# Group-normalised per-channel GELU MLP layers and a binarised 3x3 convolution

A Trainium2 kernel in raw Bass, and a series of changes to it. Each change is traced through the code, then its result is given.

The kernel transposes the input into `XT`, runs a residual MLP for each of eight channels, applies a 3x3 convolution with sign weights, and runs two more MLP layers. Each fp32 matmul operand that needs it is split into a high and a low `F32R` part: ScalarE makes the high part and VectorE the remainder. The tensor engine multiplies the parts into PSUM banks, ScalarE applies GELU, VectorE adds bias and residual, GpSimd raises variances to the power -0.5, and the sync engine issues the DMAs. The first four input transposes go to the four `ROT` banks and the other twelve share the bank `TR`. Each engine runs its own program, and counted semaphores order every use of a shared buffer or bank.

## The inputs

The reference program's inputs, by name, type and shape:

~~~text
x: float32 [2, 8, 256, 256]
L0_conv_w1: float32 [8, 256, 1024]
L0_conv_b1: float32 [8, 1024]
L0_conv_w2: float32 [8, 1024, 256]
L0_conv_b2: float32 [8, 256]
L1_conv_weight: float32 [8, 8, 3, 3]
L1_conv_bias: float32 [8]
L2_conv_w1: float32 [8, 256, 1024]
L2_conv_b1: float32 [8, 1024]
L2_conv_w2: float32 [8, 1024, 256]
L2_conv_b2: float32 [8, 256]
L3_conv_w1: float32 [8, 256, 1024]
L3_conv_b1: float32 [8, 1024]
L3_conv_w2: float32 [8, 1024, 256]
L3_conv_b2: float32 [8, 256]
~~~

## The kernel

This version passes the check below.

~~~python
from contextlib import ExitStack
import concourse.bass as bass
import concourse.mybir as mybir
F32 = mybir.dt.float32
F32R = mybir.dt.float32r
ALU = mybir.AluOpType
ACT = mybir.ActivationFunctionType
AX = mybir.AxisListType
B, C, N, D, H = 2, 8, 256, 256, 1024
PART = 128
DC = D // PART
NC = N // PART
TOK = B * N
HT = H // PART
NPAIR = C // 2
LAYERS = 3
BCOLS = C * HT + C * DC
GN_EPS = 1e-5
RING = 4
KS = 3
ROWS = PART // C
OUTR = ROWS - (KS - 1)
NBLK = -(-D // OUTR)
LASTROW = D + 2 - ROWS
NP = N + 2
DP = D + 2
TILES = -(-NBLK // 2)
CRING = 3
STORED = [-(-PART // OUTR), NBLK - 1, NBLK]
def pieces_back():
    pieces = []
    for k in range(NBLK):
        d, end = OUTR * k, min(OUTR * (k + 1), D)
        j = d - LASTROW + 1 if k == NBLK - 1 else 1
        while d < end:
            c = d // PART
            n = min(end, (c + 1) * PART) - d
            if pieces and n == OUTR and pieces[-1][3] == OUTR and pieces[-1][4] == c:
                k0, blocks, j0, nj, c, p0 = pieces.pop()
                pieces.append((k0, blocks + 1, j0, nj, c, p0))
            else:
                pieces.append((k, 1, j, n, c, d % PART))
            d, j = d + n, j + n
    return pieces
HALVED = (C - 1, C)
def units(E):
    return 2 * HT if isinstance(E, int) and E in HALVED else HT
def slots(E, layer=None):
    return HT * (E + sum(E > h for h in HALVED)) if isinstance(E, int) else HT * E + (2 * HT if layer else 0)
def evicts(E, layer=None):
    return DC * (E + sum(E > h for h in HALVED)) if isinstance(E, int) else DC * E + (2 * DC if layer else 0)
ONE_BATCH = {7: 0, 8: 1, 9: 0, 10: 1}
def batches(J):
    return (ONE_BATCH[J],) if isinstance(J, int) and J in ONE_BATCH else tuple(range(B))
def jobs_weighed(J, late):
    return B * J - sum(J > j for j in ONE_BATCH) if isinstance(J, int) else B * J - (len(ONE_BATCH) if late else 0)
USUAL = dict(sums=0, aggregate=1, mean=3, deviate=3, variance=5, eps=6, scale=7)
def jobs_of(P, ee, f):
    if not isinstance(P, int):
        if f == 0:
            return [(2 * P + ee, USUAL, 2 * P - 2 if ee else 2 * P + 2, P - 1 if ee else NPAIR)]
        return [] if ee else [(P + 7, USUAL, 2 * (P - NPAIR * f) + 2, NPAIR)]
    E = 2 * P + ee
    if E == 0:
        return [(1, dict(sums=4, aggregate=5, mean=6, deviate=6, variance=7), 2, NPAIR)]
    if E == 1:
        return [(1, dict(eps=0, scale=1), 2, NPAIR)]
    if E == 7:
        return [(6, USUAL, 4, 2),
                (7, dict(sums=10, aggregate=11, mean=12, deviate=12, variance=13, eps=13, scale=14), 6, 3)]
    if E == 8:
        return [(10, dict(sums=4, aggregate=4, mean=6, deviate=6, variance=7, eps=7, scale=7), 0, NPAIR),
                (11, dict(sums=9, aggregate=10, mean=11, deviate=11, variance=12, eps=13, scale=15), 2, NPAIR)]
    if P >= 5 and ee == 0 and P + 1 < LAYERS * NPAIR:
        return [(P + 7, USUAL, (2 * P + 2) % C, NPAIR)]
    return []
def job_for(P, f):
    if isinstance(P, int):
        return {0: 0, 1: 1, 2: 2, 3: 4, 4: 10}.get(P, P + 6)
    return P if f == 0 else P + 6
def known(value):
    return value if isinstance(value, int) else -1
def norms_of(P, ee, f):
    E = 2 * P + ee
    if isinstance(P, int) and E in HALVED:
        return {} if E == C - 1 else {7: (E, 1, 10), 10: (E + 1, 0, 9), 12: (E + 1, 1, 10)}
    if isinstance(P, int) and E == LAYERS * C - 1:
        return {}
    if ee and f == 0 and not isinstance(P, int):
        J = 2 * P
    else:
        J = job_for(P + 1 if ee else P, f)
    return {2: (E + 1, 0, J), 4: (E + 1, 1, J)}
def split_at(P, ee, t):
    E = 2 * P + ee
    if isinstance(P, int):
        if E == LAYERS * C - 1:
            return None
        if E == C:
            return t - 4 if 4 <= t < 12 else None
    return t if t < HT else None
def build(nc, x, w1, b1, w2, b2, cw, cb, out):
    x1_dram = nc.dram_tensor("x1_scratch", (C, DP, TOK), F32, kind="Internal").ap()
    x2_dram = nc.dram_tensor("x2_scratch", (B, NBLK, ROWS, C, N), F32, kind="Internal").ap()
    with ExitStack() as ctx:
        def sb(name, shape, dt=F32, where=ctx):
            return where.enter_context(nc.sbuf_tensor(name, shape, dt))
        def bank(name):
            return ctx.enter_context(nc.psum_tensor(name, [PART, 512], F32))
        def sem(name):
            return ctx.enter_context(nc.semaphore(name))
        XT = sb("XT", [PART, DC, B, C, N])
        with ExitStack() as use:
            W1raw = sb("W1raw", [PART, DC, H], F32, use)
            W2raw = sb("W2raw", [PART, HT, D], F32, use)
        with ExitStack() as use:
            Ch = sb("Ch", [PART, CRING, 2, NP], F32R, use)
            Cl = sb("Cl", [PART, CRING, 2, NP], F32R, use)
        sb("W_region", [PART, DC * H + HT * D])
        W1h = sb("W1h", [PART, 2, DC, H], F32R)
        W1l = sb("W1l", [PART, 2, DC, H], F32R)
        W2h = sb("W2h", [PART, 2, HT, D], F32R)
        W2l = sb("W2l", [PART, 2, HT, D], F32R)
        XN = sb("XN", [PART, B, DC, N])
        Xh = sb("Xh", [PART, 2, DC, B, N], F32R)
        Xl = sb("Xl", [PART, 2, DC, B, N], F32R)
        ident = sb("ident", [PART, PART])
        ones_mean = sb("ones_mean", [PART, PART])
        half = sb("half", [PART, B])
        bias_rows = sb("bias_rows", [BCOLS, LAYERS, PART])
        BT = sb("BT", [PART, LAYERS * BCOLS])
        BN = sb("BN", [PART, B, 2, 6])
        MV = sb("MV", [PART, B, 2])
        MEAN = sb("MEAN", [PART, B])
        DM = sb("DM", [PART, B])
        Q = sb("Q", [PART, B])
        VE = sb("VE", [PART, B])
        RS = sb("RS", [PART, B])
        ST = sb("ST", [PART, NPAIR + 1, 2 * B])
        CST = sb("CST", [PART, 2 * B])
        conv_rep = sb("conv_rep", [PART, C, KS * KS])
        conv_out = sb("conv_out", [PART, C * KS * KS])
        conv_bias = sb("conv_bias", [PART, 1])
        conv_mean = sb("conv_mean", [PART, 1])
        conv_abs = sb("conv_abs", [PART, C * KS * KS])
        conv_sum = sb("conv_sum", [PART, 1])
        conv_neg = sb("conv_neg", [PART, C, KS * KS])
        conv_sign = sb("conv_sign", [PART, C, KS * KS])
        diag = sb("diag", [PART, KS, C, ROWS])
        mask = sb("mask", [PART, KS, ROWS])
        band_tap = sb("band_tap", [PART, KS, C, ROWS])
        band_sum = sb("band_sum", [PART, C, ROWS])
        BAND = sb("BAND", [PART, KS, C, ROWS], F32R)
        CN = sb("CN", [PART, 2, 2, NP])
        with ExitStack() as use:
            NAT = sb("NAT", [PART, NPAIR, B, 2, NC, D], F32, use)
        with ExitStack() as use:
            XFIN = sb("XFIN", [PART, 2, DC, B, N], F32, use)
            OUTT = sb("OUTT", [PART, B, NC, D], F32, use)
        XC = sb("XC", [PART, B, NBLK, NP])
        HR = sb("HR", [PART, 2, TOK])
        Hh = sb("Hh", [PART, RING, TOK], F32R)
        Hl = sb("Hl", [PART, RING, TOK], F32R)
        G1 = [bank(f"G1_{i}") for i in range(2)]
        ACC = [[bank(f"ACC_{i}_{m}") for m in range(DC)] for i in range(2)]
        STAT = bank("STAT")
        TR = bank("TR")
        ROT = [ACC[1][0], ACC[1][1], ACC[0][0], ACC[0][1]]
        x_in = [sem(f"x_in{g}") for g in range(NPAIR)]
        w1_in, w2_in, bias_in, conv_in = sem("w1_in"), sem("w2_in"), sem("bias_in"), sem("conv_in")
        consts, diag_zero = sem("consts"), sem("diag_zero")
        in_tr, in_evac_act, in_evac_dve = sem("in_tr"), sem("in_evac_act"), sem("in_evac_dve")
        bias_tr, bias_t = sem("bias_tr"), sem("bias_t")
        bn_done, mv_done, mean_mm, dm_done = sem("bn_done"), sem("mv_done"), sem("mean_mm"), sem("dm_done")
        q_done, var_mm, ve_done, rs_done, st_done = (sem("q_done"), sem("var_mm"), sem("ve_done"), sem("rs_done"),
                                                     sem("st_done"))
        whi, wlo = sem("whi"), sem("wlo")
        xn_done, xhi, xlo = sem("xn_done"), sem("xhi"), sem("xlo")
        g1_done, gelu_done, hhi, hlo, g2_done = (sem("g1_done"), sem("gelu_done"), sem("hhi"), sem("hlo"),
                                                 sem("g2_done"))
        evicted = sem("evicted")
        prep = sem("prep")
        x1_out, xc_in = sem("x1_out"), sem("xc_in")
        x1_last = [sem(f"x1_last{b}") for b in range(B)]
        xc_last = [sem(f"xc_last{b}") for b in range(B)]
        cst_done, pads = sem("cst_done"), sem("pads")
        cn_done, chi, clo, conv_mm, cscaled, cadded = (sem("cn_done"), sem("chi"), sem("clo"), sem("conv_mm"),
                                                       sem("cscaled"), sem("cadded"))
        x2_out = [[sem(f"x2_out{b}_{n}") for n in range(len(STORED))] for b in range(B)]
        x2_in = [sem(f"x2_in{b}") for b in range(B)]
        out_tr, out_evac = sem("out_tr"), sem("out_evac")
        out_st = [sem(f"out_st{b}") for b in range(B)]
        block = ctx.enter_context(nc.Block())
        def wait(eng, s, value):
            if not isinstance(value, int) or value > 0:
                eng.wait_ge(s, value)
        def acc(E, ee, b):
            return ACC[(ee + b) % 2]
        def batch_of(E, t):
            return t // HT if units(E) > HT else None
        def width(b):
            return TOK if b is None else N
        @block.sync
        def _(sp):
            def load_x(g):
                for b in range(B):
                    sp.dma_start(NAT[:, g, b], x[b, 2 * g:2 * g + 2].rearrange("e (c p) d -> p e c d", p=PART)
                                 ).then_inc(x_in[g], 16)
            def load_w1(f, e, E):
                wait(sp, wlo, 8 * E - 4)
                sp.dma_start(W1raw[:], w1[f][e].rearrange("(c p) h -> p c h", p=PART)).then_inc(w1_in, 16)
            def load_w2(f, e, E):
                wait(sp, wlo, 8 * E)
                sp.dma_start(W2raw[:], w2[f][e].rearrange("(t p) d -> p t d", p=PART)).then_inc(w2_in, 16)
            load_x(0)
            load_w1(0, 0, 0)
            for f in range(LAYERS):
                sp.dma_start(bias_rows[0:C * HT, f, :], b1[f].rearrange("e (t p) -> (e t) p", p=PART)
                             ).then_inc(bias_in, 16)
                sp.dma_start(bias_rows[C * HT:BCOLS, f, :], b2[f].rearrange("e (c p) -> (e c) p", p=PART)
                             ).then_inc(bias_in, 16)
            load_w2(0, 0, 0)
            load_x(1)
            load_w1(0, 1, 1)
            for i in range(C):
                sp.dma_start(conv_rep[i * ROWS:(i + 1) * ROWS], cw[:, i].rearrange("o a b -> o (a b)").unsqueeze(0)
                             .broadcast_to([ROWS, C, KS * KS])).then_inc(conv_in, 16)
            sp.dma_start(conv_out[:], cw.rearrange("o i a b -> o (i a b)").unsqueeze(1)
                         .broadcast_to([C, ROWS, C * KS * KS])).then_inc(conv_in, 16)
            sp.dma_start(conv_bias[:], cb.unsqueeze(1).unsqueeze(2).broadcast_to([C, ROWS, 1])
                         ).then_inc(conv_in, 16)
            load_x(2)
            load_w2(0, 1, 1)
            load_x(3)
            def store_x1(e, bs, done):
                sp.wait_ge(evicted, evicts(e + 1) - (DC if bs == (0,) else 0))
                cols = slice(bs[0] * N, (bs[-1] + 1) * N)
                rows = x1_dram[e, :, cols].rearrange("r (b n) -> r b n", n=N)
                for i, b in enumerate(bs):
                    sp.dma_start(rows[1:D + 1, i].rearrange("(c p) n -> p c n", p=PART), XT[:, :, b, e]
                                 ).then_inc(done, 16)
                sp.dma_start(rows[0:1], XT[0:1, 0, bs[0]:bs[-1] + 1, e]).then_inc(done, 16)
                sp.dma_start(rows[D + 1:DP], XT[PART - 1:PART, DC - 1, bs[0]:bs[-1] + 1, e]).then_inc(done, 16)
            def load_xc(e, bs, stored, value, done):
                if e == 0:
                    sp.wait_ge(in_tr, B * C)
                sp.wait_ge(stored, value)
                lo, mid, hi = e * ROWS, e * ROWS + OUTR, (e + 1) * ROWS
                last = NBLK - 1
                for b in bs:
                    rows = x1_dram[e, :, b * N:(b + 1) * N]
                    sp.dma_start(XC[lo:mid, b, 0:last, 1:N + 1],
                                 rows[0:OUTR * last].rearrange("(k j) n -> j k n", j=OUTR)).then_inc(done, 16)
                    sp.dma_start(XC[mid:hi, b, 0:last - 1, 1:N + 1],
                                 rows[OUTR:OUTR * last].rearrange("(k j) n -> j k n", j=OUTR)[0:KS - 1]
                                 ).then_inc(done, 16)
                    sp.dma_start(XC[mid:hi, b, last - 1, 1:N + 1], rows[OUTR * last:OUTR * last + KS - 1]
                                 ).then_inc(done, 16)
                    sp.dma_start(XC[lo:hi, b, last, 1:N + 1], rows[LASTROW:DP]).then_inc(done, 16)
            for E in range(2, C + 1):
                f, e = divmod(E, C)
                if E >= 3:
                    store_x1(E - 3, (0, 1), x1_out)
                load_w1(f, e, E)
                if E >= 3:
                    load_xc(E - 3, (0, 1), x1_out, 64 * (E - 2), xc_in)
                load_w2(f, e, E)
            store_x1(C - 2, (0, 1), x1_out)
            load_xc(C - 2, (0, 1), x1_out, 64 * (C - 1), xc_in)
            for b in range(B):
                store_x1(C - 1, (b,), x1_last[b])
                load_xc(C - 1, (b,), x1_last[b], 48, xc_last[b])
            def read_x2(b, n):
                sp.wait_ge(x2_out[b][n], 16 * (STORED[n] - (STORED[n - 1] if n else 0)))
                for k, blocks, j, nj, c, p0 in pieces_back():
                    if k < STORED[n] and (n == 0 or k >= STORED[n - 1]):
                        sp.dma_start(XT[p0:p0 + blocks * nj, c, b],
                                     x2_dram[b, k:k + blocks, j:j + nj].rearrange("k j o n -> k j (o n)")
                                     ).then_inc(x2_in[b], 16)
            for b in range(B):
                for i in range(TILES):
                    sp.wait_ge(cadded, b * TILES + i + 1)
                    for k in range(2 * i, min(2 * i + 2, NBLK)):
                        n = sum(k >= end for end in STORED)
                        sp.dma_start(x2_dram[b, k].rearrange("j o n -> o j n"), XC[:, b, k, 1:N + 1]
                                     ).then_inc(x2_out[b][n], 16)
                    if i == STORED[0] // 2 + 2:
                        read_x2(b, 0)
                for n in range(1, len(STORED)):
                    read_x2(b, n)
            load_w1(1, 1, C + 1)
            load_w2(1, 1, C + 1)
            with sp.Fori(2, C) as e:
                load_w1(1, e, C + e)
                load_w2(1, e, C + e)
            def store_out(e, b, n):
                wait(sp, out_evac, 2 * n - 1 + b)
                sp.dma_start(out[b, e].rearrange("(c p) d -> p c d", p=PART), OUTT[:, b]).then_inc(out_st[b], 16)
            with sp.Fori(0, 3) as e:
                load_w1(2, e, 2 * C + e)
                load_w2(2, e, 2 * C + e)
            with sp.Fori(3, C) as e:
                load_w1(2, e, 2 * C + e)
                store_out(e - 3, 0, e - 2)
                load_w2(2, e, 2 * C + e)
                store_out(e - 3, 1, e - 2)
            for e in range(C - 3, C):
                for b in range(B):
                    store_out(e, b, e + 1)
            for b in range(B):
                sp.wait_ge(out_st[b], 16 * C)
        @block.gpsimd
        def _(pool):
            nc.gpsimd.memset(ident[:], 0.0).then_inc(diag_zero, 1)
            nc.gpsimd.memset(ones_mean[:], 1.0 / PART).then_inc(consts, 1)
            nc.gpsimd.memset(half[:], -0.5).then_inc(consts, 1)
            nc.gpsimd.memset(diag[:], 0.0).then_inc(diag_zero, 1)
            pool.wait_ge(diag_zero, 1)
            nc.gpsimd.affine_select(out=ident[:], in_=ident[:], compare_op=ALU.not_equal, fill=1.0, base=0,
                                    pattern=[[-1, PART]], channel_multiplier=1).then_inc(consts, 1)
            pool.wait_ge(diag_zero, 2)
            for kw in range(KS):
                nc.gpsimd.affine_select(out=diag[:, kw], in_=diag[:, kw], compare_op=ALU.not_equal, fill=1.0,
                                        base=1 - kw, pattern=[[-ROWS, C], [-1, ROWS]], channel_multiplier=1
                                        ).then_inc(consts, 1)
            def rstd(J, bs=slice(0, B)):
                wait(pool, ve_done, J + 1)
                nc.gpsimd.tensor_tensor(RS[:, bs], VE[:, bs], half[:, bs], ALU.pow).then_inc(rs_done, 1)
            def normalise_tile(q):
                b, i = divmod(q, TILES)
                own = slice(2 * i, min(2 * i + 2, NBLK))
                wait(pool, clo, q - 1)
                nc.gpsimd.tensor_scalar(CN[:, q % 2, 0:own.stop - own.start], XC[:, b, own], CST[:, b:b + 1],
                                        CST[:, B + b:B + b + 1], ALU.mult, ALU.add).then_inc(cn_done, 1)
            with pool.Fori(0, 7) as J:
                rstd(J)
            rstd(7, slice(0, 1))
            for q in range(B * TILES):
                if q % TILES == 0:
                    pool.wait_ge(cst_done, NPAIR + q // TILES)
                    pool.wait_ge(pads, 2 + 2 * (q // TILES))
                normalise_tile(q)
                if q == 7:
                    rstd(8, slice(1, 2))
                if q == 19:
                    rstd(9, slice(0, 1))
            rstd(10, slice(1, 2))
            with pool.Fori(11, 3 + 4 * NPAIR - 1) as J:
                rstd(J)
        @block.scalar
        def _(act):
            def x_evac(i):
                e, b = divmod(i, B)
                act.wait_ge(in_tr, i + 1)
                src = ROT[i] if i < 4 else TR
                nc.scalar.activation(XT[:, :, b, e], src[:].rearrange("p (c n) -> p c n", c=DC), ACT.Copy
                                     ).then_inc(in_evac_act, 1)
            def w_hi(E, par, k, layer):
                if k < 4:
                    wait(act, w1_in, 16 * (E + 1))
                    wait(act, g1_done, slots(E - 1, layer))
                    c, hh = divmod(k, 2)
                    at = slice(hh * 512, hh * 512 + 512)
                    dst, src = W1h[:, par, c, at], W1raw[:, c, at]
                else:
                    wait(act, w2_in, 16 * (E + 1))
                    wait(act, g2_done, slots(E - 1, layer))
                    at = slice(2 * (k - 4), 2 * (k - 4) + 2)
                    dst, src = W2h[:, par, at], W2raw[:, at]
                nc.scalar.activation(dst, src, ACT.Copy).then_inc(whi, 1)
            def norm(E, par, e, b, J, layer):
                wait(act, st_done, J + 1)
                wait(act, xlo, 2 * E + b - 1)
                at = XT[:, :, b, e] if isinstance(e, int) else XT[:, :, b, bass.ds(e, 1)]
                nc.scalar.activation(XN[:, b], at, ACT.Identity, bias=ST[:, NPAIR, B + b:B + b + 1],
                                     scale=ST[:, NPAIR, b:b + 1]).then_inc(xn_done, 1)
                wait(act, xn_done, 2 * E + b + 1)
                wait(act, g1_done, slots(E - 1, layer))
                nc.scalar.activation(Xh[:, par, :, b], XN[:, b], ACT.Copy).then_inc(xhi, 1)
            def gelu(E, t, func, col, layer):
                s, n = slots(E, layer) + t, width(batch_of(E, t))
                wait(act, g1_done, s + 1)
                wait(act, hlo, s - 1)
                nc.scalar.activation(HR[:, t % 2, 0:n], G1[t % 2][:, 0:n], func, bias=BT[:, bass.ds(col, 1)]
                                     ).then_inc(gelu_done, 1)
                wait(act, gelu_done, s + 1)
                wait(act, g2_done, s - RING + 1)
                nc.scalar.activation(Hh[:, t % RING, 0:n], HR[:, t % 2, 0:n], ACT.Copy).then_inc(hhi, 1)
            def out_evac_step(E, b):
                n = E - 2 * C
                wait(act, out_tr, 2 * n + b + 1)
                wait(act, out_st[b], 16 * n)
                nc.scalar.activation(OUTT[:, b].rearrange("p c d -> p (c d)"), TR[:], ACT.Copy
                                     ).then_inc(out_evac, 1)
            def pair(P, f, func):
                for ee in range(2):
                    E, e = 2 * P + ee, 2 * (P - NPAIR * f) + ee
                    norms = norms_of(P, ee, f)
                    for t in range(units(E)):
                        gelu(E, t, func, BCOLS * f + HT * e + t % HT, f)
                        k = split_at(P, ee, t)
                        if k is not None:
                            w_hi(E + 1, 1 - ee, k, f)
                        if t in norms:
                            En, b, J = norms[t]
                            en = En % C if isinstance(En, int) else e + 1
                            norm(En, En % 2 if isinstance(En, int) else 1 - ee, en, b, J, f)
                        if known(E) == 0 and t in (0, 2):
                            x_evac(4 + t)
                        if known(E) == 1 and t % 2 == 0:
                            x_evac(8 + t)
                        if f == 2 and t in (5, 7):
                            if not isinstance(P, int) or E > 2 * C:
                                out_evac_step(E - 1, (t - 5) // 2)
            for i in (0, 2):
                x_evac(i)
            for k in range(4):
                w_hi(0, 0, k, 0)
            for b in range(B):
                norm(0, 0, 0, b, 0, 0)
            for k in range(4, 8):
                w_hi(0, 0, k, 0)
            act.wait_ge(bias_t, 1)
            pair(0, 0, ACT.Gelu_apprx_tanh)
            with act.Fori(1, 3) as P:
                pair(P, 0, ACT.Gelu_apprx_tanh)
            pair(3, 0, ACT.Gelu_apprx_tanh)
            act.wait_ge(prep, 4 + KS)
            act.wait_ge(wlo, 8 * (C + 1))
            for q in range(B * TILES + 2):
                if q < B * TILES:
                    w = 1 if q % TILES == TILES - 1 else 2
                    wait(act, cn_done, q + 1)
                    wait(act, conv_mm, q - CRING + 1)
                    nc.scalar.activation(Ch[:, q % CRING, 0:w], CN[:, q % 2, 0:w], ACT.Copy).then_inc(chi, 1)
                if q >= 2:
                    w = N if (q - 2) % TILES == TILES - 1 else 2 * N
                    wait(act, conv_mm, q - 1)
                    bank_q = ROT[(q - 2) % 4][:, 0:w]
                    nc.scalar.activation(bank_q, bank_q, ACT.Identity, bias=conv_bias[:, 0:1],
                                         scale=conv_mean[:, 0:1]).then_inc(cscaled, 1)
                if q == 20:
                    norm(C, 0, 0, 0, 9, 1)
            pair(4, 1, ACT.Gelu_apprx_tanh)
            with act.Fori(5, 7) as P:
                pair(P, 1, ACT.Gelu_apprx_tanh)
            pair(7, 1, ACT.Gelu_apprx_tanh)
            pair(8, 2, ACT.Gelu)
            with act.Fori(9, 11) as P:
                pair(P, 2, ACT.Gelu)
            pair(11, 2, ACT.Gelu)
            for b in range(B):
                out_evac_step(3 * C - 1, b)
        @block.vector
        def _(dve):
            def x_evac(i):
                e, b = divmod(i, B)
                dve.wait_ge(in_tr, i + 1)
                src = ROT[i] if i < 4 else TR
                nc.vector.tensor_copy(XT[:, :, b, e], src[:].rearrange("p (c n) -> p c n", c=DC)
                                      ).then_inc(in_evac_dve, 1)
            def sums(J, e):
                for b in batches(J):
                    for i in range(2):
                        at = XT[:, :, b, e + i] if isinstance(e, int) else XT[:, :, b, bass.ds(e + i, 1)]
                        nc.vector.bn_stats(BN[:, b, i], at).then_inc(bn_done, 1)
            def sums_done(J, late=False):
                wait(dve, bn_done, 2 * (jobs_weighed(J, late) + len(batches(J))))
            def aggregate(J):
                for b in batches(J):
                    nc.vector.bn_aggr(MV[:, b], BN[:, b].rearrange("p i s -> p (i s)")).then_inc(mv_done, 1)
            def deviate(J):
                bs = batches(J)
                own = slice(bs[0], bs[-1] + 1)
                wait(dve, mean_mm, J + 1)
                nc.vector.tensor_copy(MEAN[:, own], STAT[:, own])
                nc.vector.tensor_tensor(DM[:, own], MV[:, own, 0], STAT[:, own], ALU.subtract).then_inc(dm_done, 1)
                wait(dve, dm_done, J + 1)
                for b in bs:
                    nc.vector.scalar_tensor_tensor(Q[:, b:b + 1], DM[:, b:b + 1], DM[:, b:b + 1], MV[:, b, 1:2],
                                                   ALU.mult, ALU.add).then_inc(q_done, 1)
            def add_eps(J):
                bs = batches(J)
                wait(dve, var_mm, J + 1)
                nc.vector.tensor_scalar(VE[:, bs[0]:bs[-1] + 1], STAT[:, B + bs[0]:B + bs[-1] + 1], GN_EPS, None,
                                        ALU.add).then_inc(ve_done, 1)
            def scale_shift(J, slot):
                bs = batches(J)
                own = slice(bs[0], bs[-1] + 1)
                wait(dve, rs_done, J + 1)
                at = slice(slot, slot + 1) if isinstance(slot, int) else bass.ds(slot, 1)
                nc.vector.tensor_copy(ST[:, at, own], RS[:, own].unsqueeze(1))
                nc.vector.scalar_tensor_tensor(ST[:, at, B + bs[0]:B + bs[-1] + 1], MEAN[:, own].unsqueeze(1), -1.0,
                                               RS[:, own].unsqueeze(1), ALU.mult, ALU.mult).then_inc(st_done, 1)
            def w_lo(E, par, k):
                wait(dve, whi, 8 * E + k + 1)
                if k < 4:
                    c, hh = divmod(k, 2)
                    at = slice(hh * 512, hh * 512 + 512)
                    dst, src, high = W1l[:, par, c, at], W1raw[:, c, at], W1h[:, par, c, at]
                else:
                    at = slice(2 * (k - 4), 2 * (k - 4) + 2)
                    dst, src, high = W2l[:, par, at], W2raw[:, at], W2h[:, par, at]
                nc.vector.tensor_tensor(dst, src, high.bitcast(F32), ALU.subtract).then_inc(wlo, 1)
            def x_lo(E, par, b):
                wait(dve, xhi, 2 * E + b + 1)
                nc.vector.tensor_tensor(Xl[:, par, :, b], XN[:, b], Xh[:, par, :, b].bitcast(F32), ALU.subtract
                                        ).then_inc(xlo, 1)
            def h_lo(E, t, layer):
                n = width(batch_of(E, t))
                wait(dve, hhi, slots(E, layer) + t + 1)
                nc.vector.tensor_tensor(Hl[:, t % RING, 0:n], HR[:, t % 2, 0:n],
                                        Hh[:, t % RING, 0:n].bitcast(F32), ALU.subtract).then_inc(hlo, 1)
            def evict(E, par, e, f, b=None):
                wait(dve, g2_done, slots(E, f) + (HT if b is None else (b + 1) * HT))
                if f == 2:
                    wait(dve, out_tr, 2 * (E - 2 * C) - 2)
                n = width(b)
                for m in range(DC):
                    bs = slice(0, B) if b is None else slice(b, b + 1)
                    at = XT[:, m, bs, e] if isinstance(e, int) else XT[:, m, bs, bass.ds(e, 1)]
                    dst = XFIN[:, par, m] if f == 2 else at
                    nc.vector.scalar_tensor_tensor(
                        dst, acc(E, par, b or 0)[m][:, 0:n].rearrange("p (b n) -> p b n", n=N),
                        BT[:, bass.ds(BCOLS * f + C * HT + DC * e + m, 1)],
                        at, ALU.add, ALU.add).then_inc(evicted, 1)
            def to_partitions(g, b):
                own = slice(g * PART // NPAIR, (g + 1) * PART // NPAIR)
                cols = slice(0, 2 * B) if b is None else slice(b, 2 * B, B)
                nc.vector.tensor_copy(CST[own, cols], ST[own, g, cols]).then_inc(cst_done, 1)
            def double_edges(b):
                dve.wait_ge(xc_in, 16 * 8 * (C - 1))
                dve.wait_ge(xc_last[b], 16 * 4)
                nc.vector.tensor_copy(XC[:, b, :, 0:1], XC[:, b, :, 1:2]).then_inc(pads, 1)
                nc.vector.tensor_copy(XC[:, b, :, NP - 1:NP], XC[:, b, :, N:N + 1]).then_inc(pads, 1)
            def pair(P, f):
                for ee in range(2):
                    E, e = 2 * P + ee, 2 * (P - NPAIR * f) + ee
                    jobs, norms = jobs_of(P, ee, f), norms_of(P, ee, f)
                    for t in range(units(E)):
                        for J, steps, src, slot in jobs:
                            if steps.get("aggregate") == t and steps["sums"] != t:
                                sums_done(J, f > 0)
                        if t == 2 and not (known(E) in (0, C)):
                            if known(E) == 2 * C:
                                evict(E - 1, 1 - ee, C - 1, 1)
                            elif known(E) == C + 1:
                                evict(C, 0, 0, 1, 1)
                            else:
                                evict(E - 1, 1 - ee, e - 1, f)
                        if t == HT + 2:
                            evict(E, ee, e, f, 0)
                        h_lo(E, t, f)
                        k = split_at(P, ee, t)
                        if k is not None:
                            w_lo(E + 1, 1 - ee, k)
                        for J, steps, src, slot in jobs:
                            if steps.get("sums") == t:
                                if known(E) == 0:
                                    dve.wait_ge(in_evac_act, 4)
                                    dve.wait_ge(in_evac_dve, 4)
                                if known(E) == C:
                                    dve.wait_ge(x2_in[1], 16 * len(pieces_back()))
                                if known(J) == 7:
                                    dve.wait_ge(evicted, evicts(C) - DC)
                                elif f == 0 and ee:
                                    wait(dve, evicted, evicts(2 * P, 0))
                                elif known(P) == 7 or f == 2:
                                    wait(dve, evicted, evicts(2 * P - 4, 1))
                                sums(J, src)
                            if steps.get("aggregate") == t:
                                if steps["sums"] == t:
                                    sums_done(J, f > 0)
                                aggregate(J)
                            if steps.get("deviate") == t:
                                deviate(J)
                            if steps.get("eps") == t:
                                add_eps(J)
                            if steps.get("scale") == t:
                                if not (f == 0 and ee and known(E) != 1) and known(J) != 10:
                                    wait(dve, xn_done, 2 * (2 * P + 1) + 2)
                                scale_shift(J, slot)
                        if t in norms:
                            En, b, J = norms[t]
                            x_lo(En, En % 2 if isinstance(En, int) else 1 - ee, b)
                        if known(E) == 0 and t in (1, 3):
                            x_evac(4 + t)
                        if known(E) == 1 and t % 2 == 1:
                            x_evac(8 + t)
                        if known(E) == C - 1 and t == HT:
                            dve.wait_ge(st_done, 7)
                            for g in range(NPAIR - 1):
                                to_partitions(g, None)
                        if known(E) == C - 1 and t == 14:
                            dve.wait_ge(st_done, 8)
                            to_partitions(NPAIR - 1, 0)
            for i in (1, 3):
                x_evac(i)
            dve.wait_ge(in_evac_act, 2)
            dve.wait_ge(in_evac_dve, 2)
            sums(0, 0)
            sums_done(0)
            aggregate(0)
            deviate(0)
            add_eps(0)
            scale_shift(0, NPAIR)
            for k in range(4):
                w_lo(0, 0, k)
            for b in range(B):
                x_lo(0, 0, b)
            dve.wait_ge(bias_tr, LAYERS)
            nc.vector.tensor_copy(BT[:], TR[:, 0:LAYERS * BCOLS]).then_inc(bias_t, 1)
            for k in range(4, 8):
                w_lo(0, 0, k)
            dve.wait_ge(bias_t, 1)
            pair(0, 0)
            dve.wait_ge(conv_in, 16 * (C + 2))
            dve.wait_ge(consts, 3 + KS)
            nc.vector.tensor_scalar(conv_neg[:], conv_rep[:], 0.0, None, ALU.is_lt).then_inc(prep, 1)
            nc.vector.scalar_tensor_tensor(conv_abs[:], conv_out[:], -1.0, conv_out[:], ALU.mult, ALU.max,
                                           accum_out=conv_sum[:]).then_inc(prep, 1)
            for kw in range(KS):
                nc.vector.tensor_reduce(mask[:, kw], diag[:, kw].rearrange("p c j -> p j c"), AX.X, ALU.add
                                        ).then_inc(prep, 1)
            dve.wait_ge(prep, 2 + KS)
            nc.vector.scalar_tensor_tensor(conv_sign[:], conv_rep[:], 0.0, conv_neg[:], ALU.is_gt, ALU.subtract
                                           ).then_inc(prep, 1)
            nc.vector.tensor_scalar(conv_mean[:], conv_sum[:], 1.0 / (C * KS * KS), None, ALU.mult).then_inc(prep, 1)
            dve.wait_ge(prep, 4 + KS)
            done = 4 + KS
            sign = conv_sign[:].rearrange("p o (a b) -> p a o b", a=KS)
            for kh in range(KS):
                for kw in range(KS):
                    nc.vector.tensor_tensor(band_tap[:, kw],
                                            sign[:, kh, :, kw:kw + 1].broadcast_to([PART, C, ROWS]),
                                            mask[:, kw:kw + 1, :].broadcast_to([PART, C, ROWS]), ALU.mult
                                            ).then_inc(prep, 1)
                done += KS
                dve.wait_ge(prep, done)
                nc.vector.tensor_tensor(band_sum[:], band_tap[:, 0], band_tap[:, 1], ALU.add).then_inc(prep, 1)
                done += 1
                dve.wait_ge(prep, done)
                nc.vector.tensor_tensor(BAND[:, kh], band_sum[:], band_tap[:, 2], ALU.add).then_inc(prep, 1)
                done += 1
                dve.wait_ge(prep, done)
            dve.wait_ge(in_evac_act, B * C // 2)
            dve.wait_ge(in_evac_dve, B * C // 2)
            with dve.Fori(1, 3) as P:
                pair(P, 0)
            pair(3, 0)
            double_edges(0)
            for q in range(B * TILES + 2):
                if q < B * TILES:
                    w = 1 if q % TILES == TILES - 1 else 2
                    wait(dve, chi, q + 1)
                    nc.vector.tensor_tensor(Cl[:, q % CRING, 0:w], CN[:, q % 2, 0:w],
                                            Ch[:, q % CRING, 0:w].bitcast(F32), ALU.subtract).then_inc(clo, 1)
                if q >= 2:
                    b, i = divmod(q - 2, TILES)
                    own = slice(2 * i, min(2 * i + 2, NBLK))
                    w = own.stop - own.start
                    wait(dve, cscaled, q - 1)
                    at = XC[:, b, own, 1:N + 1]
                    nc.vector.tensor_tensor(at, ROT[(q - 2) % 4][:, 0:w * N].rearrange("p (k n) -> p k n", k=w),
                                            at, ALU.add).then_inc(cadded, 1)
                if q == 1:
                    evict(C - 1, 1, C - 1, 0, 1)
                if q == 2:
                    dve.wait_ge(evicted, evicts(C))
                    sums(8, C - 2)
                if q == 3:
                    sums_done(8)
                    aggregate(8)
                if q == 4:
                    deviate(8)
                if q == 6:
                    add_eps(8)
                if q == 8:
                    scale_shift(8, NPAIR - 1)
                    dve.wait_ge(st_done, 9)
                    to_partitions(NPAIR - 1, 1)
                    double_edges(1)
                if q == 16:
                    dve.wait_ge(x2_in[0], 16 * len(pieces_back()))
                    sums(9, 0)
                if q == 17:
                    sums_done(9)
                    aggregate(9)
                if q == 18:
                    deviate(9)
                if q == 19:
                    add_eps(9)
                    scale_shift(9, NPAIR)
                if q == 21:
                    x_lo(C, 0, 0)
            pair(4, 1)
            with dve.Fori(5, 7) as P:
                pair(P, 1)
            pair(7, 1)
            pair(8, 2)
            with dve.Fori(9, 11) as P:
                pair(P, 2)
            pair(11, 2)
            evict(3 * C - 1, 1, C - 1, 2)
        @block.tensor
        def _(pe):
            def x_transpose(i):
                e, b = divmod(i, B)
                if i % (2 * B) == 0:
                    pe.wait_ge(x_in[e // 2], 32)
                if i == 4:
                    pe.wait_ge(bias_t, 1)
                if i > 4:
                    pe.wait_ge(in_evac_dve if i % 2 == 0 else in_evac_act, (i + 1) // 2)
                dst = ROT[i] if i < 4 else TR
                for c in range(DC):
                    for r in range(NC):
                        at = c * N + r * PART
                        ins = nc.tensor.transpose(dst[:, at:at + PART],
                                                  NAT[:, e // 2, b, e % 2, r, c * PART:(c + 1) * PART], ident[:])
                ins.then_inc(in_tr, 1)
            def mean_over_partitions(J, late=False):
                bs = batches(J)
                wait(pe, mv_done, jobs_weighed(J, late) + len(bs))
                wait(pe, ve_done, J)
                nc.tensor.matmul(STAT[:, bs[0]:bs[-1] + 1], ones_mean[:], MV[:, bs[0]:bs[-1] + 1, 0], start=True,
                                 stop=True).then_inc(mean_mm, 1)
            def variance_over_partitions(J, late=False):
                bs = batches(J)
                wait(pe, q_done, jobs_weighed(J, late) + len(bs))
                nc.tensor.matmul(STAT[:, B + bs[0]:B + bs[-1] + 1], ones_mean[:], Q[:, bs[0]:bs[-1] + 1], start=True,
                                 stop=True).then_inc(var_mm, 1)
            def g1(E, ee, t, layer):
                b = batch_of(E, t)
                wait(pe, gelu_done, slots(E, layer) + t - 1)
                if t % HT == 0:
                    wait(pe, xlo, 2 * E + (2 if b is None else b + 1))
                    wait(pe, wlo, 8 * E + 4)
                t8 = t % HT
                col = slice(t8 * PART, (t8 + 1) * PART)
                parts = [(w, xx, c) for c in range(DC) for w, xx in ((W1l, Xh), (W1h, Xl), (W1h, Xh))]
                for n, (w, xx, c) in enumerate(parts):
                    rhs = xx[:, ee, c].rearrange("p b n -> p (b n)") if b is None else xx[:, ee, c, b]
                    ins = nc.tensor.matmul(G1[t % 2][:, 0:width(b)], w[:, ee, c, col], rhs,
                                           start=n == 0, stop=n == len(parts) - 1)
                ins.then_inc(g1_done, 1)
            def g2(E, ee, t, layer):
                b = batch_of(E, t)
                n, s, t8 = width(b), slots(E, layer) + t, t % HT
                banks = acc(E, ee, b or 0)
                wait(pe, hhi, s + 1)
                if t8 == 0:
                    wait(pe, wlo, 8 * E + 8)
                    last = known(E) == C + 1 or (known(E) == C - 1 and b == 1)
                    wait(pe, evicted, evicts(E, layer) if last else evicts(E - 1, layer))
                for m in range(DC):
                    col = slice(m * PART, (m + 1) * PART)
                    high = Hh[:, t % RING, 0:n]
                    nc.tensor.matmul(banks[m][:, 0:n], W2l[:, ee, t8, col], high, start=t8 == 0, stop=False)
                    nc.tensor.matmul(banks[m][:, 0:n], W2h[:, ee, t8, col], high, start=False, stop=False)
                wait(pe, hlo, s + 1)
                for m in range(DC):
                    col = slice(m * PART, (m + 1) * PART)
                    ins = nc.tensor.matmul(banks[m][:, 0:n], W2h[:, ee, t8, col], Hl[:, t % RING, 0:n],
                                           start=False, stop=t8 == HT - 1)
                ins.then_inc(g2_done, 1)
            def out_transpose(E, par, b):
                n = E - 2 * C
                wait(pe, evicted, evicts(E + 1, 2))
                wait(pe, out_evac, 2 * n + b)
                for r in range(NC):
                    for c in range(DC):
                        at = r * D + c * PART
                        ins = nc.tensor.transpose(TR[:, at:at + PART], XFIN[:, par, c, b, r * PART:(r + 1) * PART],
                                                  ident[:])
                ins.then_inc(out_tr, 1)
            def pair(P, f):
                for ee in range(2):
                    E = 2 * P + ee
                    jobs = jobs_of(P, ee, f)
                    for t in range(units(E)):
                        g1(E, ee, t, f)
                        if t >= 2:
                            g2(E, ee, t - 2, f)
                        elif not (known(E) in (0, C)):
                            g2(E - 1, 1 - ee, t + units(E - 1) - 2, f)
                        for J, steps, src, slot in jobs:
                            if steps.get("mean") == t:
                                mean_over_partitions(J, f > 0)
                            if steps.get("variance") == t:
                                variance_over_partitions(J, f > 0)
                        if known(E) == 0 and t < 4:
                            x_transpose(4 + t)
                        if known(E) == 1:
                            x_transpose(8 + t)
                        if f == 2 and t in (4, 6) and (not isinstance(P, int) or E > 2 * C):
                            out_transpose(E - 1, 1 - ee, t // 2 - 2)
            def drain(E, f):
                for t in (units(E) - 2, units(E) - 1):
                    g2(E, 1, t, f)
            pe.wait_ge(consts, 3)
            for i in range(4):
                x_transpose(i)
            mean_over_partitions(0)
            variance_over_partitions(0)
            pe.wait_ge(bias_in, 16 * 2 * LAYERS)
            for f in range(LAYERS):
                nc.tensor.transpose(TR[:, f * BCOLS:(f + 1) * BCOLS], bias_rows[:, f, :], ident[0:BCOLS, 0:BCOLS]
                                    ).then_inc(bias_tr, 1)
            pair(0, 0)
            with pe.Fori(1, 3) as P:
                pair(P, 0)
            pair(3, 0)
            drain(C - 1, 0)
            pe.wait_ge(prep, 4 + KS + KS * (KS + 2))
            for q in range(B * TILES):
                w = 1 if q % TILES == TILES - 1 else 2
                if q == 4:
                    mean_over_partitions(8)
                if q == 6:
                    variance_over_partitions(8)
                if q == 18:
                    mean_over_partitions(9)
                if q == 19:
                    variance_over_partitions(9)
                if q == 2:
                    pe.wait_ge(evicted, evicts(C))
                wait(pe, clo, q + 1)
                wait(pe, cadded, q - 3)
                parts = [(xx, kh) for kh in range(KS) for xx in (Cl, Ch)]
                for n, (xx, kh) in enumerate(parts):
                    ins = nc.tensor.matmul(ROT[q % 4][:, 0:w * N].rearrange("p (k n) -> p k n", k=w),
                                           BAND[:, kh].rearrange("p o j -> p (o j)"),
                                           xx[:, q % CRING, 0:w, kh:kh + N], start=n == 0, stop=n == len(parts) - 1)
                ins.then_inc(conv_mm, 1)
            pair(4, 1)
            with pe.Fori(5, 8) as P:
                pair(P, 1)
            pair(8, 2)
            with pe.Fori(9, 11) as P:
                pair(P, 2)
            pair(11, 2)
            drain(3 * C - 1, 2)
            for b in range(B):
                out_transpose(3 * C - 1, 1, b)
_INS = {"x": (B, C, N, D)}
for _l in ("L0", "L2", "L3"):
    _INS.update({f"{_l}_conv_w1": (C, D, H), f"{_l}_conv_b1": (C, H), f"{_l}_conv_w2": (C, H, D),
                 f"{_l}_conv_b2": (C, D)})
_INS.update({"L1_conv_weight": (C, C, KS, KS), "L1_conv_bias": (C,)})
def kernel(**inputs):
    import numpy as np
    import concourse.bacc as bacc
    from concourse.bass_utils import run_bass_kernel_spmd
    nc = bacc.Bacc("TRN2", target_bir_lowering=False, num_devices=1)
    arrays, t = {}, {}
    for name, shape in _INS.items():
        arrays[f"in_{name}"] = np.ascontiguousarray(inputs[name])
        t[name] = nc.dram_tensor(f"in_{name}", shape, F32, kind="ExternalInput").ap()
    out = nc.dram_tensor("out_x", (B, C, N, D), F32, kind="ExternalOutput").ap()
    layers = ("L0", "L2", "L3")
    build(nc, t["x"], *([t[f"{name}_conv_{p}"] for name in layers] for p in ("w1", "b1", "w2", "b2")),
          t["L1_conv_weight"], t["L1_conv_bias"], out)
    r = run_bass_kernel_spmd(nc, [arrays], core_ids=[0])
    return r.results[0]["out_x"]
~~~

## The check

Each version is built for the chip and then run in the instruction-level simulator with its race detector on. The run must end, and the outputs must be finite and agree with the reference within bounds. A version can fail by a data race (a PSUM bank conflict among them), a semaphore race, a deadlock, NaN or inf, wrong values, a read of memory that it has not written, or a refusal by the build. The simulator fills memory that was never written with NaN and refuses most reads of bytes that still belong to an earlier tile.

## Change 1, to the kernel above

~~~diff
--- before.py
+++ after.py
@@ -127,6 +127,7 @@
         ident = sb("ident", [PART, PART])
         ones_mean = sb("ones_mean", [PART, PART])
         half = sb("half", [PART, B])
+        gelu_table = sb("gelu_table", [PART, B])
         bias_rows = sb("bias_rows", [BCOLS, LAYERS, PART])
         BT = sb("BT", [PART, LAYERS * BCOLS])
         BN = sb("BN", [PART, B, 2, 6])
@@ -200,6 +201,8 @@
             return t // HT if units(E) > HT else None
         def width(b):
             return TOK if b is None else N
+        def evacuated(i):
+            return (in_evac_dve, i // 2 - 2) if i % 2 == 0 else (in_evac_act, i // 2 + 3)
         @block.sync
         def _(sp):
             def load_x(g):
@@ -412,7 +415,9 @@
                         if f == 2 and t in (5, 7):
                             if not isinstance(P, int) or E > 2 * C:
                                 out_evac_step(E - 1, (t - 5) // 2)
-            for i in (0, 2):
+            act.wait_ge(consts, 2)
+            nc.scalar.activation(gelu_table[:], half[:], ACT.Gelu_apprx_tanh)
+            for i in range(4):
                 x_evac(i)
             for k in range(4):
                 w_hi(0, 0, k, 0)
@@ -456,8 +461,7 @@
             def x_evac(i):
                 e, b = divmod(i, B)
                 dve.wait_ge(in_tr, i + 1)
-                src = ROT[i] if i < 4 else TR
-                nc.vector.tensor_copy(XT[:, :, b, e], src[:].rearrange("p (c n) -> p c n", c=DC)
+                nc.vector.tensor_copy(XT[:, :, b, e], TR[:].rearrange("p (c n) -> p c n", c=DC)
                                       ).then_inc(in_evac_dve, 1)
             def sums(J, e):
                 for b in batches(J):
@@ -557,8 +561,8 @@
                         for J, steps, src, slot in jobs:
                             if steps.get("sums") == t:
                                 if known(E) == 0:
-                                    dve.wait_ge(in_evac_act, 4)
-                                    dve.wait_ge(in_evac_dve, 4)
+                                    for i in (7, 8):
+                                        dve.wait_ge(*evacuated(i))
                                 if known(E) == C:
                                     dve.wait_ge(x2_in[1], 16 * len(pieces_back()))
                                 if known(J) == 7:
@@ -594,17 +598,18 @@
                         if known(E) == C - 1 and t == 14:
                             dve.wait_ge(st_done, 8)
                             to_partitions(NPAIR - 1, 0)
-            for i in (1, 3):
-                x_evac(i)
-            dve.wait_ge(in_evac_act, 2)
-            dve.wait_ge(in_evac_dve, 2)
-            sums(0, 0)
+            for i in range(4):
+                e, b = divmod(i, B)
+                dve.wait_ge(in_tr, i + 1)
+                nc.vector.bn_stats(BN[:, b, e], ROT[i][:]).then_inc(bn_done, 1)
             sums_done(0)
             aggregate(0)
             deviate(0)
+            w_lo(0, 0, 0)
             add_eps(0)
+            w_lo(0, 0, 1)
             scale_shift(0, NPAIR)
-            for k in range(4):
+            for k in (2, 3):
                 w_lo(0, 0, k)
             for b in range(B):
                 x_lo(0, 0, b)
@@ -643,8 +648,8 @@
                 nc.vector.tensor_tensor(BAND[:, kh], band_sum[:], band_tap[:, 2], ALU.add).then_inc(prep, 1)
                 done += 1
                 dve.wait_ge(prep, done)
-            dve.wait_ge(in_evac_act, B * C // 2)
-            dve.wait_ge(in_evac_dve, B * C // 2)
+            for i in (B * C - 1, B * C):
+                dve.wait_ge(*evacuated(i))
             with dve.Fori(1, 3) as P:
                 pair(P, 0)
             pair(3, 0)
@@ -711,7 +716,7 @@
                 if i == 4:
                     pe.wait_ge(bias_t, 1)
                 if i > 4:
-                    pe.wait_ge(in_evac_dve if i % 2 == 0 else in_evac_act, (i + 1) // 2)
+                    pe.wait_ge(*evacuated(i))
                 dst = ROT[i] if i < 4 else TR
                 for c in range(DC):
                     for r in range(NC):
~~~

The first four input transposes are all evacuated on ScalarE, VectorE takes its first statistics straight from the `ROT` banks, a Gelu activation is issued early, two `w_lo` calls move up, and evacuation waits use `evacuated(i)`. Two things are to be checked: whether ScalarE and VectorE never access one `ROT` bank at the same time, and whether `norm` reads `XT` only after `x_evac` has written it.

VectorE's prologue now waits `dve.wait_ge(in_tr, i + 1)` and issues `nc.vector.bn_stats(BN[:, b, e], ROT[i][:])`. ScalarE's `x_evac(i)` waits `act.wait_ge(in_tr, i + 1)` and reads the same `ROT[i]`, all 512 columns on 128 partitions. For i = 0 both are released when `in_tr` reaches 1, and `ROT[0]` is `ACC[1][0]`, one bank. `bn_done` is awaited only by VectorE's own `sums_done`, and VectorE's first wait on `in_evac_act` stands later, in `pair(0, 0)`. No wait orders the two reads in either direction. The Trainium skill's page "PSUM — Partial Sum Buffer" says that two engines in one bank and quadrant at once collide, two reads included.

On ScalarE the four `x_evac` calls stand ahead of `w_hi(0, 0, 0)` in a FIFO queue. VectorE's `w_lo(0, 0, 1)` waits for `whi` 2 before `scale_shift(0, NPAIR)` raises the `st_done` that `norm` awaits, so the `XT` read is ordered. The unordered access to `ROT[0]` remains and is a data race.

Verdict: it fails with a data race.

Result: the version failed with a data race.

~~~text
PsumBankConflict: PSUM bank conflict (core 0): Activation READ(ACC_1_0) and the earlier DVE READ(ACC_1_0) both use PSUM bank 4, partitions 0-31, and nothing orders them: the earlier instruction is DVE instruction #1 and engine Activation is only synchronized with DVE instructions through #0. Two engines may not access one 2048-byte PSUM bank within the same 32-partition quadrant at the same time, reads included and whether or not their bytes overlap (here partitions 0-127 on DVE and 0-127 on Activation): the bank is one single-ported RAM per partition and the hardware does not arbitrate. On trn2 the NEFF runs to completion and NRT reports TRAINIUM_NC_ERROR_TYPE_PSUM_COLLISION (NRT_EXEC_COMPLETED_WITH_ERR, code 1004), a colliding read can return corrupted data and a colliding Activation or DVE write is mostly dropped; measured for every pairing of a PE write, an Activation read or write and a DVE read or write in one block, clean across quadrants and across banks. Order the two with a semaphore wait, or put them on different banks. (neuron-cc's scheduler fences such pairs, in a pass concourse does not run; Tile serializes the accesses to each PSUM bank.)
[cut]
~~~

## Change 2, to the kernel above

~~~diff
--- before.py
+++ after.py
@@ -127,6 +127,7 @@
         ident = sb("ident", [PART, PART])
         ones_mean = sb("ones_mean", [PART, PART])
         half = sb("half", [PART, B])
+        gelu_table = sb("gelu_table", [PART, B])
         bias_rows = sb("bias_rows", [BCOLS, LAYERS, PART])
         BT = sb("BT", [PART, LAYERS * BCOLS])
         BN = sb("BN", [PART, B, 2, 6])
@@ -200,6 +201,8 @@
             return t // HT if units(E) > HT else None
         def width(b):
             return TOK if b is None else N
+        def evacuated(i):
+            return (in_evac_dve, i // 2 - 2) if i % 2 == 0 else (in_evac_act, i // 2 + 3)
         @block.sync
         def _(sp):
             def load_x(g):
@@ -352,6 +355,8 @@
             def x_evac(i):
                 e, b = divmod(i, B)
                 act.wait_ge(in_tr, i + 1)
+                if i < 4:
+                    act.wait_ge(bn_done, i + 1)
                 src = ROT[i] if i < 4 else TR
                 nc.scalar.activation(XT[:, :, b, e], src[:].rearrange("p (c n) -> p c n", c=DC), ACT.Copy
                                      ).then_inc(in_evac_act, 1)
@@ -412,7 +417,9 @@
                         if f == 2 and t in (5, 7):
                             if not isinstance(P, int) or E > 2 * C:
                                 out_evac_step(E - 1, (t - 5) // 2)
-            for i in (0, 2):
+            act.wait_ge(consts, 2)
+            nc.scalar.activation(gelu_table[:], half[:], ACT.Gelu_apprx_tanh)
+            for i in range(4):
                 x_evac(i)
             for k in range(4):
                 w_hi(0, 0, k, 0)
@@ -456,8 +463,7 @@
             def x_evac(i):
                 e, b = divmod(i, B)
                 dve.wait_ge(in_tr, i + 1)
-                src = ROT[i] if i < 4 else TR
-                nc.vector.tensor_copy(XT[:, :, b, e], src[:].rearrange("p (c n) -> p c n", c=DC)
+                nc.vector.tensor_copy(XT[:, :, b, e], TR[:].rearrange("p (c n) -> p c n", c=DC)
                                       ).then_inc(in_evac_dve, 1)
             def sums(J, e):
                 for b in batches(J):
@@ -557,8 +563,8 @@
                         for J, steps, src, slot in jobs:
                             if steps.get("sums") == t:
                                 if known(E) == 0:
-                                    dve.wait_ge(in_evac_act, 4)
-                                    dve.wait_ge(in_evac_dve, 4)
+                                    for i in (7, 8):
+                                        dve.wait_ge(*evacuated(i))
                                 if known(E) == C:
                                     dve.wait_ge(x2_in[1], 16 * len(pieces_back()))
                                 if known(J) == 7:
@@ -594,17 +600,18 @@
                         if known(E) == C - 1 and t == 14:
                             dve.wait_ge(st_done, 8)
                             to_partitions(NPAIR - 1, 0)
-            for i in (1, 3):
-                x_evac(i)
-            dve.wait_ge(in_evac_act, 2)
-            dve.wait_ge(in_evac_dve, 2)
-            sums(0, 0)
+            for i in range(4):
+                e, b = divmod(i, B)
+                dve.wait_ge(in_tr, i + 1)
+                nc.vector.bn_stats(BN[:, b, e], ROT[i][:]).then_inc(bn_done, 1)
             sums_done(0)
             aggregate(0)
             deviate(0)
+            w_lo(0, 0, 0)
             add_eps(0)
+            w_lo(0, 0, 1)
             scale_shift(0, NPAIR)
-            for k in range(4):
+            for k in (2, 3):
                 w_lo(0, 0, k)
             for b in range(B):
                 x_lo(0, 0, b)
~~~

The first four evacuations move to ScalarE behind a `bn_done` wait, VectorE takes its first statistics from `ROT`, two `w_lo` calls move up, and one wait site adopts `evacuated(i)`. Two things are to be checked: whether ScalarE's `XT` writes are ordered before the `norm` that reads them, and whether every remaining wait on `in_evac_act` and `in_evac_dve` names a count that is reached and covers its data.

ScalarE's program now starts with the Gelu activation, `x_evac(0)` to `x_evac(3)`, four `w_hi` casts, then `norm`. VectorE's `w_lo(0, 0, 1)` waits for `whi` 2, raised by casts behind the evacuations in ScalarE's FIFO queue. Only then does `scale_shift(0, NPAIR)` raise the `st_done` that `norm` awaits, so the `XT` writes are ordered before that read.

`x_transpose` keeps `pe.wait_ge(in_evac_dve if i % 2 == 0 else in_evac_act, (i + 1) // 2)`. For i = 5 this asks `in_evac_act` for 3. ScalarE now counts 1 to 4 for transposes 0 to 3 and 5 for transpose 4, so `x_evac(2)` already satisfies it. The tensor engine may write transpose 5 into `TR` while `x_evac(4)` reads transpose 4 there: same bank, all partitions, no order.

Other waits are wrong too. For i = 6, `in_evac_dve` must reach 3, which needs transpose 9, issued later by the blocked engine. VectorE's `in_evac_dve` wait for `B * C // 2` asks for 8 of 6 increments. Transpose 5 precedes both, so the race on `TR` is met first.

Verdict: it fails with a data race.

Result: the version failed with a data race.

~~~text
PsumBankConflict: PSUM bank conflict (core 0): Activation READ(TR) and the earlier PE WRITE(TR) both use PSUM bank 7, partitions 0-31, and nothing orders them: the earlier instruction is PE instruction #41 and engine Activation is only synchronized with PE instructions through #31. Two engines may not access one 2048-byte PSUM bank within the same 32-partition quadrant at the same time, reads included and whether or not their bytes overlap (here partitions 0-127 on PE and 0-127 on Activation): the bank is one single-ported RAM per partition and the hardware does not arbitrate. On trn2 the NEFF runs to completion and NRT reports TRAINIUM_NC_ERROR_TYPE_PSUM_COLLISION (NRT_EXEC_COMPLETED_WITH_ERR, code 1004), a colliding read can return corrupted data and a colliding Activation or DVE write is mostly dropped; measured for every pairing of a PE write, an Activation read or write and a DVE read or write in one block, clean across quadrants and across banks. Order the two with a semaphore wait, or put them on different banks. (neuron-cc's scheduler fences such pairs, in a pass concourse does not run; Tile serializes the accesses to each PSUM bank.)
[cut]
~~~

## Change 3, to the kernel above

~~~diff
--- before.py
+++ after.py
@@ -602,9 +602,11 @@
             sums_done(0)
             aggregate(0)
             deviate(0)
+            w_lo(0, 0, 0)
             add_eps(0)
+            w_lo(0, 0, 1)
             scale_shift(0, NPAIR)
-            for k in range(4):
+            for k in (2, 3):
                 w_lo(0, 0, k)
             for b in range(B):
                 x_lo(0, 0, b)
~~~

The first two `w_lo` calls of the prologue move between `deviate`, `add_eps` and `scale_shift`, and the others stay after them. Two things are to be checked: whether the `whi` counts that the moved calls wait for are reached without anything `scale_shift` produces, and whether `W1raw` and `W1h` hold their final values when the moved calls read them.

`w_lo(0, 0, 0)` waits for `whi` 1 and `w_lo(0, 0, 1)` for `whi` 2. ScalarE raises these in `w_hi(0, 0, 0)` and `w_hi(0, 0, 1)`, which follow `x_evac(0)` and `x_evac(2)` and precede the first `norm`. The evacuations need `in_tr` 1 and 3. The casts need `w1_in` 16, and their `g1_done` value, `slots(-1, 0)`, is -8, so `wait` emits nothing. ScalarE's first wait on `st_done` is in `norm`, after the first four casts. The counts are therefore reached without `add_eps` or `scale_shift`, and no circle forms.

`W1raw` is filled by `load_w1(0, 0, 0)`, and `w_hi` waits for its full `w1_in` count. The next load into it waits for `wlo` 4, which takes the first four `w_lo` calls, still issued in the order 0, 1, 2, 3. Calls 0 and 1 read the two 512-column halves of chunk 0 of `W1h`, each covered by its own `whi` count. Parity 0 of `W1h` is next written for E = 2, whose `w1_in` 48 needs a load that waits for `wlo` 12. Both operands are final when read.

Verdict: it passes the check.

Result: the version passed the check.

## Change 4, on top of change 3

~~~diff
--- before.py
+++ after.py
@@ -127,6 +127,7 @@
         ident = sb("ident", [PART, PART])
         ones_mean = sb("ones_mean", [PART, PART])
         half = sb("half", [PART, B])
+        gelu_table = sb("gelu_table", [PART, B])
         bias_rows = sb("bias_rows", [BCOLS, LAYERS, PART])
         BT = sb("BT", [PART, LAYERS * BCOLS])
         BN = sb("BN", [PART, B, 2, 6])
@@ -200,6 +201,8 @@
             return t // HT if units(E) > HT else None
         def width(b):
             return TOK if b is None else N
+        def evacuated(i):
+            return (in_evac_dve, i // 2 - 2) if i % 2 == 0 else (in_evac_act, i // 2 + 3)
         @block.sync
         def _(sp):
             def load_x(g):
@@ -352,6 +355,8 @@
             def x_evac(i):
                 e, b = divmod(i, B)
                 act.wait_ge(in_tr, i + 1)
+                if i < 4:
+                    act.wait_ge(bn_done, i + 1)
                 src = ROT[i] if i < 4 else TR
                 nc.scalar.activation(XT[:, :, b, e], src[:].rearrange("p (c n) -> p c n", c=DC), ACT.Copy
                                      ).then_inc(in_evac_act, 1)
@@ -412,7 +417,9 @@
                         if f == 2 and t in (5, 7):
                             if not isinstance(P, int) or E > 2 * C:
                                 out_evac_step(E - 1, (t - 5) // 2)
-            for i in (0, 2):
+            act.wait_ge(consts, 2)
+            nc.scalar.activation(gelu_table[:], half[:], ACT.Gelu_apprx_tanh)
+            for i in range(4):
                 x_evac(i)
             for k in range(4):
                 w_hi(0, 0, k, 0)
@@ -557,8 +564,8 @@
                         for J, steps, src, slot in jobs:
                             if steps.get("sums") == t:
                                 if known(E) == 0:
-                                    dve.wait_ge(in_evac_act, 4)
-                                    dve.wait_ge(in_evac_dve, 4)
+                                    for i in (7, 8):
+                                        dve.wait_ge(*evacuated(i))
                                 if known(E) == C:
                                     dve.wait_ge(x2_in[1], 16 * len(pieces_back()))
                                 if known(J) == 7:
@@ -594,11 +601,10 @@
                         if known(E) == C - 1 and t == 14:
                             dve.wait_ge(st_done, 8)
                             to_partitions(NPAIR - 1, 0)
-            for i in (1, 3):
-                x_evac(i)
-            dve.wait_ge(in_evac_act, 2)
-            dve.wait_ge(in_evac_dve, 2)
-            sums(0, 0)
+            for i in range(4):
+                e, b = divmod(i, B)
+                dve.wait_ge(in_tr, i + 1)
+                nc.vector.bn_stats(BN[:, b, e], ROT[i][:]).then_inc(bn_done, 1)
             sums_done(0)
             aggregate(0)
             deviate(0)
@@ -645,8 +651,8 @@
                 nc.vector.tensor_tensor(BAND[:, kh], band_sum[:], band_tap[:, 2], ALU.add).then_inc(prep, 1)
                 done += 1
                 dve.wait_ge(prep, done)
-            dve.wait_ge(in_evac_act, B * C // 2)
-            dve.wait_ge(in_evac_dve, B * C // 2)
+            for i in (B * C - 1, B * C):
+                dve.wait_ge(*evacuated(i))
             with dve.Fori(1, 3) as P:
                 pair(P, 0)
             pair(3, 0)
@@ -713,7 +719,7 @@
                 if i == 4:
                     pe.wait_ge(bias_t, 1)
                 if i > 4:
-                    pe.wait_ge(in_evac_dve if i % 2 == 0 else in_evac_act, (i + 1) // 2)
+                    pe.wait_ge(*evacuated(i))
                 dst = ROT[i] if i < 4 else TR
                 for c in range(DC):
                     for r in range(NC):
~~~

ScalarE evacuates the first four transposes behind `bn_done`, VectorE takes its first statistics from `ROT`, an early Gelu activation is added, and evacuation waits use `evacuated(i)`. Two things are to be checked: whether some chain of waits orders ScalarE's `XT` writes before the `norm` that reads them, and whether `evacuated(i)` names the engine and count that finished transpose `i - 1` at every wait.

ScalarE issues `x_evac(0)` to `x_evac(3)`, four `w_hi` casts, then `norm`. The Trainium skill's page "PSUM — Partial Sum Buffer" states that ScalarE's queue is strict FIFO and that an increment on an engine instruction fires at its completion. VectorE's `w_lo(0, 0, 0)` and `w_lo(0, 0, 1)` wait for `whi` 1 and 2, raised by casts behind the evacuations, and stand before `scale_shift(0, NPAIR)`. The `st_done` of 1 that `norm` awaits therefore implies finished `XT` writes. For i < 4, `x_evac(i)` also waits for `bn_done` i + 1, so each `ROT` bank is read by VectorE first; those `bn_stats` need only `in_tr`, which closes no circle.

ScalarE evacuates 0 to 3, then 4, 6, 8, 10, 12, 14, for counts 1 to 10. VectorE evacuates 5, 7, 9, 11, 13, 15, for counts 1 to 6. `evacuated(5)` is `in_evac_act` 5, transpose 4; `evacuated(6)` is `in_evac_dve` 1, transpose 5; each further pair adds one to both. At `sums`, indices 7 and 8 give 6 and 2, covering transposes 4 to 7. Indices 15 and 16 give 10 and 6, covering all.

Verdict: it passes the check.

Result: the version passed the check.

## Change 5, on top of change 4

~~~diff
--- before.py
+++ after.py
@@ -463,8 +463,7 @@
             def x_evac(i):
                 e, b = divmod(i, B)
                 dve.wait_ge(in_tr, i + 1)
-                src = ROT[i] if i < 4 else TR
-                nc.vector.tensor_copy(XT[:, :, b, e], src[:].rearrange("p (c n) -> p c n", c=DC)
+                nc.vector.tensor_copy(XT[:, :, b, e], TR[:].rearrange("p (c n) -> p c n", c=DC)
                                       ).then_inc(in_evac_dve, 1)
             def sums(J, e):
                 for b in batches(J):
@@ -601,10 +600,11 @@
                         if known(E) == C - 1 and t == 14:
                             dve.wait_ge(st_done, 8)
                             to_partitions(NPAIR - 1, 0)
-            for i in range(4):
-                e, b = divmod(i, B)
-                dve.wait_ge(in_tr, i + 1)
-                nc.vector.bn_stats(BN[:, b, e], ROT[i][:]).then_inc(bn_done, 1)
+            for i in (1, 3):
+                x_evac(i)
+            dve.wait_ge(in_evac_act, 2)
+            dve.wait_ge(in_evac_dve, 2)
+            sums(0, 0)
             sums_done(0)
             aggregate(0)
             deviate(0)
~~~

VectorE's `x_evac` now always reads `TR`, and VectorE's prologue again evacuates transposes 1 and 3 and calls `sums(0, 0)` after waits on `in_evac_act` and `in_evac_dve`. Two things are to be checked: whether `TR` holds transposes 1 and 3 when VectorE copies them, and whether ScalarE's `bn_done` waits and VectorE's `in_evac_act` wait can both be satisfied in program order.

`x_transpose` picks `dst = ROT[i] if i < 4 else TR`, so transposes 1 and 3 land in `ROT[1]` and `ROT[3]`. VectorE's prologue starts with `x_evac(1)`, which waits for `in_tr` 2 and copies `TR`. The first writes to `TR` are the tensor engine's bias transposes, and these follow `mean_over_partitions(0)`, which waits for `mv_done` 2. `mv_done` comes from VectorE's `aggregate(0)`, later in VectorE's program than `x_evac(1)`. Nothing has written `TR` when this copy reads it. On a chip the copy would put stale PSUM contents into `XT`.

ScalarE's `x_evac(0)` waits for `bn_done` 1 before it can raise `in_evac_act`. VectorE raises `bn_done` first in `sums(0, 0)`, which stands after `dve.wait_ge(in_evac_act, 2)`. ScalarE needs `bn_done` at 1 while it is 0, and VectorE needs `in_evac_act` at 2 while it is 0, so these two waits form a closed circle. `x_evac(1)` precedes that wait and needs only `in_tr` 2, which the tensor engine reaches without VectorE, so the read of unwritten `TR` is met first.

Verdict: it reads memory that it has not written, or goes out of bounds.

Result: the version read memory that it had not written, or went out of bounds.

~~~text
RuntimeError: Attempt to read data for psum tensor TR (id: 8) accessed memory that's uninitialized
~~~

## Change 6, on top of change 4

~~~diff
--- before.py
+++ after.py
@@ -463,8 +463,7 @@
             def x_evac(i):
                 e, b = divmod(i, B)
                 dve.wait_ge(in_tr, i + 1)
-                src = ROT[i] if i < 4 else TR
-                nc.vector.tensor_copy(XT[:, :, b, e], src[:].rearrange("p (c n) -> p c n", c=DC)
+                nc.vector.tensor_copy(XT[:, :, b, e], TR[:].rearrange("p (c n) -> p c n", c=DC)
                                       ).then_inc(in_evac_dve, 1)
             def sums(J, e):
                 for b in batches(J):
@@ -608,11 +607,9 @@
             sums_done(0)
             aggregate(0)
             deviate(0)
-            w_lo(0, 0, 0)
             add_eps(0)
-            w_lo(0, 0, 1)
             scale_shift(0, NPAIR)
-            for k in (2, 3):
+            for k in range(4):
                 w_lo(0, 0, k)
             for b in range(B):
                 x_lo(0, 0, b)
~~~

VectorE's `x_evac` now always reads `TR`, and all prologue `w_lo` calls run after `scale_shift`. Two things are to be checked: whether each remaining VectorE `x_evac` call has its transpose in `TR`, and whether the `st_done` that `norm` waits for still implies that ScalarE's own `x_evac` writes to `XT` have completed.

VectorE calls `x_evac(4 + t)` for E = 0 with t in (1, 3) and `x_evac(8 + t)` for E = 1 with odd t: indices 5, 7, 9, 11, 13 and 15. `x_transpose` sends every index from 4 up to `TR`, and the prologue uses `bn_stats` on `ROT` instead. The fixed source is right for all six calls.

`x_evac(0)` on ScalarE writes `XT[:, :, 0, 0]`, and `norm(0, 0, 0, 0, 0, 0)` on ScalarE reads it. The only effective wait in `norm` ahead of that read is `st_done` 1, since the `xlo` value is -1. `st_done` comes from `scale_shift`, behind `rs_done`, `var_mm`, `mean_mm` and `bn_done`. Those chains start from `in_tr`, and none contains a completion by ScalarE. The `whi` waits of all `w_lo` calls now follow `scale_shift`, and `in_evac_act` is first awaited in `pair(0, 0)`.

FIFO position behind the writer is not a wait. The Trainium skill's page "VectorE: DVE Perf Modes" treats a same-engine read after write as needing a semaphore and reports stale reads on ScalarE too. The read of `XT` is unordered against its write, which is a data race.

Verdict: it fails with a data race.

Result: the version failed with a data race.

~~~text
RaceCondition: Single-core race (core 0)
READ(XT) without proper synchronization with prior op WRITE(XT) which is Activation instruction #2, but this READ is only synchronized with Activation instructions through #0.
Prior Instruction I-500 : ACT Activation wait:S[bn_done]>=1 out=[dt.float32@XT_set:[[8192, 128], [4096, 2], [1, 256]]] in=[dt.float32@ACC_1_0_set:[[512, 128], [1, 512]], 0, 1, 0] func=ActivationFunctionType.Copy  update:S[in_evac_act]++1
Current Instruction I-519 : ACT Activation wait:S[st_done]>=1 out=[dt.float32@XN_set:[[1024, 128], [1, 512]]] in=[dt.float32@XT_set:[[8192, 128], [4096, 2], [1, 256]], dt.float32@ST_set+18:[[20, 128], [1, 1]], dt.float32@ST_set+16:[[20, 128], [1, 1]], 0] func=ActivationFunctionType.Identity  update:S[xn_done]++1
~~~
